# A change to a kernel

A Trainium2 kernel in raw Bass for eight cores. Each change is traced through the code before it is run; then its result is given, and at the end why.

## The inputs

The reference program's inputs, by name, type and shape, before any split over the cores:

~~~text
dense_ctx: float32 [1024, 16]
ids: int32 [1024, 32]
tbl_0: float32 [12500, 64]
tbl_1: float32 [125000, 64]
tbl_2: float32 [1250, 64]
tbl_3: float32 [125000, 64]
tbl_4: float32 [125000, 64]
tbl_5: float32 [1000, 64]
tbl_6: float32 [1250, 64]
tbl_7: float32 [1000, 64]
tbl_8: float32 [1250, 64]
tbl_9: float32 [1250, 64]
tbl_10: float32 [12500, 64]
tbl_11: float32 [1000, 64]
tbl_12: float32 [1000, 64]
tbl_13: float32 [1000, 64]
tbl_14: float32 [12500, 64]
tbl_15: float32 [1250, 64]
tbl_16: float32 [12500, 64]
tbl_17: float32 [1250, 64]
tbl_18: float32 [1250, 64]
tbl_19: float32 [1250, 64]
tbl_20: float32 [1250, 64]
tbl_21: float32 [12500, 64]
tbl_22: float32 [12500, 64]
tbl_23: float32 [1000, 64]
tbl_24: float32 [1000, 64]
tbl_25: float32 [12500, 64]
tbl_26: float32 [1000, 64]
tbl_27: float32 [1000, 64]
tbl_28: float32 [1000, 64]
tbl_29: float32 [1250, 64]
tbl_30: float32 [1250, 64]
tbl_31: float32 [1000, 64]
W_top1: float32 [208, 512]
b_top1: float32 [512]
W_top2: float32 [512, 256]
b_top2: float32 [256]
W_top3: float32 [256, 1]
L0_rec_w0: float32 [128, 1024]
L0_rec_b0: float32 [128]
L0_rec_w1: float32 [128, 2048]
L0_rec_b1: float32 [128]
~~~

## The kernel

This version passes the check below.

~~~python
from contextlib import ExitStack
import numpy as np
import concourse.bass as bass
from concourse import mybir
F32 = mybir.dt.float32
F32R = mybir.dt.float32r
I32 = mybir.dt.int32
ALU = mybir.AluOpType
ACT = mybir.ActivationFunctionType
AXIS = mybir.AxisListType
CORES = 8
P = 128
FIELDS = 32
DIM = 64
HID = 64
DIRECT = 64
OUT = HID + DIRECT
N = 512
SPT = N // DIM
HALF = FIELDS // 2
GATHERS = FIELDS * SPT // P
X_ROWS = 2 * FIELDS
GROUPS = P // FIELDS
RIGHTS = FIELDS // GROUPS
UNIT = RIGHTS // 2
LEFTS = HID // FIELDS
PLAIN = (0, 0)
SPLIT = ((0, UNIT), (1, 0), (1, UNIT))
NSPLIT = len(SPLIT)
PLAINS = UNIT // 2
MIXED = UNIT - PLAINS
FIRST = 1
OTHERS = slice(0, NSPLIT, 2)
LEFT0_STEP = 4
X_SLOTS = 3
OTHER_SLOTS = 2
STACK_SLOTS = 2
PAIR_TILES = 2
SPREAD = 2
ALONE = 2 * PAIR_TILES
SETS = ((2, 3, 4), (5, 6, 7))
SET_AT = (1, 8)
PAIR_ROWS = HALF * PAIR_TILES
STACK = 3 * PAIR_ROWS
FIRST_GATHERS = 14
EARLY_GATHERS = 21
EARLY_WRITES = 10
WRITE_AHEAD = 8
LATE = (0, 2, 3, 5, 7, 9, 11)
WARM = 7
KIND_ALONE = UNIT
KIND_STACK = UNIT + 1
FIRST_KINDS = UNIT + 1
KINDS = FIRST_KINDS + PAIR_TILES
def build(nc, ids, table, spreads, w0_pairs, w0_stacks, w1_blocks, W_top1, W_top2, columns, dense, out):
    S = dense.shape[1]
    DENSE = dense.shape[0]
    TILES = S // SPT
    H1, H2 = W_top1.shape[1], W_top2.shape[1]
    M1, M2 = H1 // P, H2 // P
    LOW = DIRECT + DENSE
    assert FIELDS * 2 == HID == DIM and HALF * SPT == P and TILES % PAIR_TILES == 0
    assert M1 == 2 * LEFTS and M2 == 2 and LOW <= P and EARLY_GATHERS + LATE[-1] == GATHERS * TILES
    x_dram = nc.dram_tensor("x_rows", (TILES, X_ROWS, N), F32, kind="Internal").ap()
    with ExitStack() as ctx:
        def sb(name, shape, dt=F32):
            return ctx.enter_context(nc.sbuf_tensor(name, shape, dt))
        def ps(name, shape):
            return ctx.enter_context(nc.psum_tensor(name, shape, F32))
        def sem(name):
            return ctx.enter_context(nc.semaphore(name))
        id_base = sb("id_base", [P, GATHERS * TILES + GATHERS], I32)
        table_rows = sb("table_rows", [P, GATHERS * TILES], I32)
        rows = sb("rows", [P, TILES, GATHERS, DIM])
        xrot = sb("xrot", [P, X_SLOTS, RIGHTS, N])
        xoth = sb("xoth", [P, OTHER_SLOTS, N])
        turns = sb("turns", [P, UNIT + 2, P])
        xt = sb("xt", [FIELDS, SPREAD, N])
        xlow = sb("xlow", [P, N])
        xhigh = sb("xhigh", [P, N])
        z0 = sb("z0", [P, UNIT, N])
        za = sb("za", [PAIR_TILES * FIELDS, N])
        za_early = sb("za_early", [FIELDS, SPREAD, N])
        zq = sb("zq", [P, N])
        zqh = sb("zqh", [P, N], F32R)
        zql = sb("zql", [P, N], F32R)
        zps = sb("zps", [P, STACK_SLOTS, N], F32R)
        zp = sb("zp", [P, PLAINS, N])
        zmh = sb("zmh", [P, MIXED, N], F32R)
        zml = sb("zml", [P, MIXED, N], F32R)
        z = sb("z", [P, NSPLIT, UNIT, N])
        zh = sb("zh", [P, NSPLIT, UNIT, N], F32R)
        zl = sb("zl", [P, NSPLIT, UNIT, N], F32R)
        sum_low = sb("sum_low", [P, S])
        sum_high = sb("sum_high", [P, S])
        w0 = sb("w0", [P, KINDS, OUT])
        wp = sb("wp", [P, PAIR_TILES, OUT], F32R)
        w1p = sb("w1p", [P, UNIT, OUT])
        w1mh = sb("w1mh", [P, MIXED, OUT], F32R)
        w1ml = sb("w1ml", [P, MIXED, OUT], F32R)
        w1h = sb("w1h", [P, NSPLIT, UNIT, OUT], F32R)
        w1l = sb("w1l", [P, NSPLIT, UNIT, OUT], F32R)
        cols = sb("cols", [P, columns.shape[1]])
        hA = sb("hA", [P, M1, S])
        hB = sb("hB", [P, M2, S])
        yrow = sb("yrow", [1, S])
        flat = z[:, :, :, :].rearrange("p i j n -> p i (j n)")
        w0_ab = flat[:, 1, 0:2 * FIRST_KINDS * OUT].rearrange("p (e k o) -> p e k o", e=2, k=FIRST_KINDS)
        w1s = flat[:, 2, 0:NSPLIT * UNIT * OUT].rearrange("p (i j o) -> p i j o", i=NSPLIT, j=UNIT)
        w0_st = hA[:, :, :].rearrange("p m s -> p (m s)").rearrange("p (e k o) -> p e k o", e=2, k=PAIR_TILES)
        flat_rows = rows[:, :, :, :].rearrange("p t g d -> p (t g d)")
        wA = flat_rows[:, 0:2 * H1].rearrange("p (k n) -> p k n", k=2)
        wB = flat_rows[:, 2 * H1:2 * H1 + M1 * H2].rearrange("p (m n) -> p m n", m=M1)
        x32 = zps[:, 0:SPREAD, :].bitcast(F32)
        bias0 = cols[:, 0:1]
        bias1 = cols[:, 1:2]
        biasA = cols[:, 2:2 + M1]
        biasB = cols[:, 2 + M1:2 + M1 + M2]
        wC = cols[:, 2 + M1 + M2:2 + M1 + 2 * M2]
        y0 = ps("y0", [P, N])
        other = ps("other", [P, N])
        y1 = ps("y1", [P, 2, N])
        topA = ps("topA", [P, LEFTS + MIXED, N])
        left = topA[:, 0:LEFTS, :]
        spread = [[y1[:, 0, :], y1[:, 1, :], topA[:, LEFTS, :], topA[:, LEFTS + 1, :]],
                  [y1[:, 1, :], topA[:, 1, :], y1[:, 1, :], topA[:, 1, :]]]
        turned = [y1[0:FIELDS, 0, :], y1[0:FIELDS, 1, :]]
        zm = topA[:, LEFTS:LEFTS + MIXED, :]
        def first_layer(t):
            return y1[:, 1, :] if t == 1 else y0[:]
        ids_in = sem("ids_in")
        rows_known = sem("rows_known")
        gathered = [sem(f"gathered{t}") for t in range(TILES)]
        x_written = [sem(f"x_written{t}") for t in range(TILES)]
        w0_in = sem("w0_in")
        cols_in = sem("cols_in")
        w1_in = [sem(f"w1_in{i}") for i in range(2)]
        w1p_in = sem("w1p_in")
        top_in = sem("top_in")
        w0_stack_in = sem("w0_stack_in")
        w0_folded = sem("w0_folded")
        stack_folded = sem("stack_folded")
        wp_high = sem("wp_high")
        wp_low = sem("wp_low")
        w1_high = sem("w1_high")
        w1_low = sem("w1_low")
        spreads_in = sem("spreads_in")
        x32_in = [sem(f"x32_in{t}") for t in range(SPREAD)]
        zeros_made = sem("zeros_made")
        t_spread = sem("t_spread")
        t_copied = sem("t_copied")
        x_spread = sem("x_spread")
        x_copied = sem("x_copied")
        x_first_in = [sem(f"x_first_in{s}") for s in range(X_SLOTS)]
        x_second_in = [sem(f"x_second_in{s}") for s in range(X_SLOTS)]
        other_in = [sem(f"other_in{s}") for s in range(OTHER_SLOTS)]
        other_ready = sem("other_ready")
        alone_in = [sem(f"alone_in{t}") for t in range(ALONE)]
        alone_made = sem("alone_made")
        alone_late_made = sem("alone_late_made")
        set_in = sem("set_in")
        set_made = sem("set_made")
        set_high = sem("set_high")
        set_low = sem("set_low")
        stack_in = [sem(f"stack_in{s}") for s in range(STACK_SLOTS)]
        left_ready = [sem(f"left_ready{i}") for i in range(LEFTS)]
        z0_made = sem("z0_made")
        plain_made = sem("plain_made")
        z_made = [sem(f"z_made{i}") for i in range(NSPLIT)]
        z_high = [sem(f"z_high{i}") for i in range(NSPLIT)]
        z_low = [sem(f"z_low{i}") for i in range(NSPLIT)]
        l0_done = sem("l0_done")
        plain_done = sem("plain_done")
        mixed_made = sem("mixed_made")
        mixed_high = sem("mixed_high")
        mixed_low = sem("mixed_low")
        mixed_high_done = sem("mixed_high_done")
        mixed_low_done = sem("mixed_low_done")
        w1m_high = sem("w1m_high")
        w1m_low = sem("w1m_low")
        high_done = [sem(f"high_done{i}") for i in range(NSPLIT)]
        low_done = [sem(f"low_done{i}") for i in range(NSPLIT)]
        direct_relu = sem("direct_relu")
        direct_summed = sem("direct_summed")
        last_relu = sem("last_relu")
        last_summed = sem("last_summed")
        hA_mm = sem("hA_mm")
        hA_ready = [sem(f"hA_ready{e}") for e in range(2)]
        hB_mm = sem("hB_mm")
        hB_ready = sem("hB_ready")
        y_mm = sem("y_mm")
        y_ready = sem("y_ready")
        y_out = sem("y_out")
        X_LOADS = GROUPS * 16
        OTHER_LOADS = GROUPS * 16
        STACK_LOADS = 3 * 16
        LEFT_PARTS = (2, 4)
        LOWER, UPPER = range(GROUPS // 2), range(GROUPS // 2, GROUPS)
        LAST = TILES - 1
        block = ctx.enter_context(nc.Block())
        def at_least(eng, s, value):
            if value > 0:
                eng.wait_ge(s, value)
        def view(ap, offset, dims):
            return bass.AP(ap.tensor, ap.offset + offset, [list(ap.ap[0])] + [list(d) for d in dims])
        def x_rows(t, row, dims):
            return bass.AP(x_dram.tensor, x_dram.offset + (t * X_ROWS + row) * N, [list(d) for d in dims])
        def set_pairs_before(k):
            return sum(len(s) for s in SETS[:k])
        def first_loads(t):
            return (t // X_SLOTS + (1 if t % X_SLOTS >= SPREAD else 0)) * X_LOADS
        def second_loads(t):
            return (t // X_SLOTS + 1) * X_LOADS
        def load_x(eng, t, halves, groups=range(GROUPS)):
            s = t % X_SLOTS
            for h in halves:
                for g in groups:
                    src = x_rows(t, RIGHTS * g + UNIT * h, [[N, FIELDS], [1, UNIT * N]])
                    eng.dma_start(
                        xrot[FIELDS * g:FIELDS * (g + 1), s, UNIT * h:UNIT * (h + 1), :].rearrange("p j n -> p (j n)"),
                        src).then_inc((x_second_in if h else x_first_in)[s], 16)
        def load_x32(eng, t, g):
            mine = slice(HALF * g, HALF * (g + 1))
            eng.dma_start(x32[mine, t, :].rearrange("f (s d) -> f s d", d=DIM), rows[:, t, g, :]).then_inc(x32_in[t], 16)
        def other_loads(t):
            return t // OTHER_SLOTS * OTHER_LOADS
        def load_alone(eng, t):
            g = FIELDS * (t - SPREAD)
            for part, row in ((xlow, 0), (xhigh, HALF)):
                eng.dma_start(part[g:g + FIELDS, :],
                              x_rows(t, row, [[N, FIELDS], [1, N]])).then_inc(alone_in[t], 16)
        def write_x(eng, t, copy):
            dst = x_rows(t, copy * FIELDS, [[DIM, P], [HALF * N, GATHERS], [1, DIM]])
            eng.dma_start(dst, rows[:, t, :, :]).then_inc(x_written[t], 16)
        def load_other(eng, t, groups=range(GROUPS)):
            for g in groups:
                eng.dma_start(xoth[FIELDS * g:FIELDS * (g + 1), t % OTHER_SLOTS, :],
                              x_rows(t, LEFT0_STEP * g, [[N, FIELDS], [1, N]])).then_inc(other_in[t % OTHER_SLOTS], 16)
        @block.gpsimd
        def _(pool):
            pool.wait_ge(ids_in, 16)
            nc.gpsimd.tensor_tensor(
                table_rows[:].rearrange("p (t g) -> p t g", g=GATHERS),
                id_base[:, 0:GATHERS * TILES].rearrange("p (t g) -> p t g", g=GATHERS),
                view(id_base[:], GATHERS * TILES, [[0, TILES], [1, GATHERS]]),
                ALU.add).then_inc(rows_known, 1)
            pool.wait_ge(rows_known, 1)
            def gather(n):
                t, g = divmod(n, GATHERS)
                pool.indirect_dma_start(
                    out=rows[:, t, g, :], out_offset=None, in_=table,
                    in_offset=bass.IndirectOffsetOnAxis(ap=table_rows[:, n:n + 1], axis=0),
                ).then_inc(gathered[t], 16)
            def low1(i, t):
                pool.wait_ge(z_high[i], t + 1)
                at_least(pool, low_done[i], t)
                nc.gpsimd.tensor_tensor(zl[:, i, :, :], z[:, i, :, :], zh[:, i, :, :].bitcast(F32),
                                        ALU.subtract).then_inc(z_low[i], 1)
            def products_alone_late():
                for t in range(SPREAD, ALONE):
                    pool.wait_ge(alone_in[t], 32)
                mine = slice(0, PAIR_TILES * FIELDS)
                nc.gpsimd.tensor_tensor(za[:], xlow[mine, :], xhigh[mine, :], ALU.mult).then_inc(alone_late_made, 1)
            def products_set(k):
                pool.wait_ge(set_in, 32 * set_pairs_before(k + 1))
                if k:
                    pool.wait_ge(set_high, k)
                    pool.wait_ge(set_low, k)
                mine = slice(0, PAIR_ROWS * len(SETS[k]))
                nc.gpsimd.tensor_tensor(zq[mine, :], xlow[mine, :], xhigh[mine, :], ALU.mult).then_inc(set_made, 1)
            def low_set(k):
                pool.wait_ge(set_high, k + 1)
                if k:
                    for s in range(STACK_SLOTS):
                        used = [n for n in range(SETS[0][0], SETS[k][0]) if n % STACK_SLOTS == s]
                        pool.wait_ge(stack_in[s], len(used) * STACK_LOADS)
                mine = slice(0, PAIR_ROWS * len(SETS[k]))
                nc.gpsimd.tensor_tensor(zql[mine, :], zq[mine, :], zqh[mine, :].bitcast(F32),
                                        ALU.subtract).then_inc(set_low, 1)
            def gather_late(t):
                if t < len(LATE):
                    for n in range(LATE[t - 1], LATE[t]):
                        gather(EARLY_GATHERS + n)
            for n in range(FIRST_GATHERS):
                gather(n)
            pool.wait_ge(x_copied, UNIT * SPREAD)
            for n in range(FIRST_GATHERS, EARLY_GATHERS):
                gather(n)
            low1(FIRST, 0)
            low1(0, 0)
            products_alone_late()
            low1(2, 0)
            for t in range(1, TILES):
                low1(0, t)
                if t in SET_AT:
                    products_set(SET_AT.index(t))
                gather_late(t)
                if t < LAST:
                    low1(1, t)
                if t in SET_AT:
                    low_set(SET_AT.index(t))
                if t < LAST:
                    low1(2, t)
        @block.sync
        def _(sp):
            sp.dma_start(id_base[:], ids).then_inc(ids_in, 16)
            def load_set(k):
                for m, n in enumerate(SETS[k]):
                    g = PAIR_ROWS * m
                    both = [[N, HALF], [X_ROWS * N, PAIR_TILES], [1, N]]
                    sp.dma_start(xlow[g:g + PAIR_ROWS, :], x_rows(PAIR_TILES * n, 0, both)).then_inc(set_in, 16)
                    sp.dma_start(xhigh[g:g + PAIR_ROWS, :], x_rows(PAIR_TILES * n, HALF, both)).then_inc(set_in, 16)
            def stack_pair(n):
                k = next(k for k, s in enumerate(SETS) if n in s)
                g = PAIR_ROWS * SETS[k].index(n)
                s = n % STACK_SLOTS
                sp.wait_ge(set_high, k + 1)
                sp.wait_ge(set_low, k + 1)
                if n > SETS[0][0] + 1:
                    sp.wait_ge(l0_done, PAIR_TILES * (n - 1))
                for part, source in enumerate((zqh, zqh, zql)):
                    sp.dma_start(zps[PAIR_ROWS * part:PAIR_ROWS * (part + 1), s, :].bitcast(F32),
                                 source[g:g + PAIR_ROWS, :].bitcast(F32)).then_inc(stack_in[s], 16)
            sp.wait_ge(gathered[0], 16 * GATHERS)
            sp.wait_ge(zeros_made, 2)
            load_x32(sp, 0, 0)
            for copy in range(2):
                write_x(sp, 0, copy)
            sp.wait_ge(gathered[1], 16 * GATHERS)
            for g in range(GATHERS):
                load_x32(sp, 1, g)
            for copy in range(2):
                write_x(sp, 1, copy)
            sp.wait_ge(gathered[2], 16 * GATHERS)
            for copy in range(2):
                write_x(sp, 2, copy)
            sp.wait_ge(x_written[0], 32)
            load_x(sp, 0, [1])
            sp.wait_ge(gathered[3], 16 * GATHERS)
            for copy in range(2):
                write_x(sp, 3, copy)
            sp.wait_ge(x_written[2], 32)
            load_other(sp, 2)
            load_x(sp, 2, [0])
            load_alone(sp, 2)
            sp.wait_ge(x_written[3], 32)
            load_alone(sp, 3)
            sp.wait_ge(x_written[1], 32)
            load_x(sp, 1, [1])
            load_x(sp, 2, [1])
            for t in range(4, EARLY_WRITES):
                sp.wait_ge(gathered[t], 16 * GATHERS)
                for copy in range(2):
                    write_x(sp, t, copy)
            for t in range(TILES):
                if EARLY_WRITES <= t + WRITE_AHEAD < TILES:
                    sp.wait_ge(gathered[t + WRITE_AHEAD], 16 * GATHERS)
                    for copy in range(2):
                        write_x(sp, t + WRITE_AHEAD, copy)
                n = t // PAIR_TILES + 1
                if t % PAIR_TILES == 0 and ALONE <= PAIR_TILES * n < TILES:
                    stack_pair(n)
                if t + X_SLOTS < TILES:
                    u = t + X_SLOTS
                    sp.wait_ge(x_written[u], 32)
                    sp.wait_ge(other_ready, u - OTHER_SLOTS + 1)
                    load_other(sp, u)
                    sp.wait_ge(plain_made, t + 1)
                    sp.wait_ge(mixed_made, t + 1)
                    sp.wait_ge(z_made[1], t + 1)
                    load_x(sp, u, [0])
                    sp.wait_ge(z_made[0], t + 1)
                    sp.wait_ge(z_made[2], t + 1)
                    load_x(sp, u, [1])
                if t + 1 in SET_AT:
                    k = SET_AT.index(t + 1)
                    for m in SETS[k]:
                        for u in range(PAIR_TILES * m, PAIR_TILES * (m + 1)):
                            sp.wait_ge(x_written[u], 32)
                    if k:
                        sp.wait_ge(set_made, k)
                    else:
                        sp.wait_ge(alone_late_made, 1)
                    load_set(k)
                if t == TILES - X_SLOTS:
                    for u in range(TILES):
                        sp.wait_ge(x_written[u], 32)
                    sp.dma_start(sum_low[DIRECT:LOW, :], dense).then_inc(top_in, 16)
                    sp.dma_start(wA[0:LOW, 0, :], W_top1[0:LOW, :]).then_inc(top_in, 16)
                    sp.dma_start(wA[:, 1, :], W_top1[LOW:LOW + OUT, :]).then_inc(top_in, 16)
                    sp.dma_start(wB, W_top2.rearrange("(m p) n -> p m n", p=P)).then_inc(top_in, 16)
            sp.wait_ge(y_ready, 1)
            sp.dma_start(out.rearrange("b a -> a b"), yrow[0:1, :]).then_inc(y_out, 16)
            sp.wait_ge(y_out, 16)
        @block.scalar
        def _(act):
            def place_other(t):
                act.wait_ge(other_in[t % OTHER_SLOTS], other_loads(t))
                act.wait_ge(z0_made, UNIT * t)
                nc.scalar.activation(other[:], xoth[:, t % OTHER_SLOTS, :], ACT.Copy).then_inc(other_ready, 1)
            def hidden_out(t, i):
                act.wait_ge(l0_done, t + 1)
                if i == 0:
                    at_least(act, plain_made, t)
                    at_least(act, mixed_made, t)
                    at_least(act, z_made[0], t)
                else:
                    at_least(act, z_made[1], t)
                    at_least(act, z_made[2], t)
                pieces = ((0, 0, HID), (HID, 0, HID)) if i == 0 else tuple(
                    (FIELDS * g, FIELDS * (1 - g % 2), FIELDS) for g in range(GROUPS))
                for dst, h, n in pieces:
                    nc.scalar.activation(left[dst:dst + n, i, :], first_layer(t)[DIRECT + h:DIRECT + h + n, :], ACT.Relu,
                                         bias=bias0[DIRECT + h:DIRECT + h + n, :]).then_inc(left_ready[i], 1)
            def direct_out(t):
                act.wait_ge(l0_done, t + 1)
                nc.scalar.activation(first_layer(t)[0:DIRECT, :], first_layer(t)[0:DIRECT, :], ACT.Relu,
                                     bias=bias0[0:DIRECT, :]).then_inc(direct_relu, 1)
            def last_out(t):
                act.wait_ge(low_done[NSPLIT - 1], t + 1)
                nc.scalar.activation(y1[:, t % 2, :], y1[:, t % 2, :], ACT.Relu, bias=bias1).then_inc(last_relu, 1)
            def round1(i, t):
                act.wait_ge(z_made[i], t + 1)
                at_least(act, high_done[i], t)
                at_least(act, z_low[i], t)
                nc.scalar.activation(zh[:, i, :, :], z[:, i, :, :], ACT.Copy).then_inc(z_high[i], 1)
            def round_mixed(t):
                act.wait_ge(mixed_made, t + 1)
                at_least(act, mixed_high_done, t)
                at_least(act, mixed_low, t)
                nc.scalar.activation(zmh[:], zm, ACT.Copy).then_inc(mixed_high, 1)
            def round_set(k):
                act.wait_ge(set_made, k + 1)
                if k:
                    for s in range(STACK_SLOTS):
                        used = [n for n in range(SETS[0][0], SETS[k][0]) if n % STACK_SLOTS == s]
                        act.wait_ge(stack_in[s], len(used) * STACK_LOADS)
                rows_of = slice(0, PAIR_ROWS * len(SETS[k]))
                nc.scalar.activation(zqh[rows_of, :], zq[rows_of, :], ACT.Copy).then_inc(set_high, 1)
            def copy_spread(t, j):
                act.wait_ge(x_spread, UNIT * t + j + 1)
                nc.scalar.activation(xrot[:, t, j, :], spread[t][j], ACT.Copy).then_inc(x_copied, 1)
            def copy_turned(t):
                act.wait_ge(t_spread, t + 1)
                nc.scalar.activation(xt[:, t, :], turned[t], ACT.Copy).then_inc(t_copied, 1)
            act.dma_start(cols[:], columns).then_inc(cols_in, 16)
            act.wait_ge(zeros_made, 1)
            act.dma_start(turns[0:FIELDS, :, :], spreads).then_inc(spreads_in, 16)
            act.wait_ge(ids_in, 16)
            nc.scalar.activation(hB[:, 0, 0:1], id_base[:, 0:1].bitcast(F32), ACT.Copy)
            act.dma_start(w0_ab, w0_pairs).then_inc(w0_in, 16)
            act.wait_ge(gathered[0], 16 * GATHERS)
            act.wait_ge(zeros_made, 2)
            load_x32(act, 0, 1)
            act.dma_start(w1p[:], w1_blocks[:, 0, :, :]).then_inc(w1p_in, 16)
            act.dma_start(w1s[:, FIRST, :, :], w1_blocks[:, 1 + FIRST, :, :]).then_inc(w1_in[0], 16)
            act.dma_start(w0_st, w0_stacks).then_inc(w0_stack_in, 16)
            act.dma_start(w1s[:, OTHERS, :, :], w1_blocks[:, 1 + OTHERS.start:1 + OTHERS.stop:OTHERS.step, :, :]).then_inc(w1_in[1], 16)
            for j in range(UNIT):
                copy_spread(0, j)
            copy_turned(0)
            act.wait_ge(w1p_in, 16)
            nc.scalar.activation(w1mh[:], w1p[:, PLAINS:UNIT, :], ACT.Copy).then_inc(w1m_high, 1)
            act.wait_ge(w1_in[0], 16)
            nc.scalar.activation(w1h[:, FIRST, :, :], w1s[:, FIRST, :, :], ACT.Copy).then_inc(w1_high, 1)
            act.wait_ge(stack_folded, 1)
            nc.scalar.activation(wp[0:STACK, :, :], w0[0:STACK, KIND_STACK:KINDS, :], ACT.Copy).then_inc(wp_high, 1)
            act.wait_ge(w1_in[1], 16)
            nc.scalar.activation(w1h[:, OTHERS, :, :], w1s[:, OTHERS, :, :], ACT.Copy).then_inc(w1_high, 1)
            act.wait_ge(cols_in, 16)
            hidden_out(0, 0)
            copy_spread(1, 0)
            copy_spread(1, 1)
            direct_out(0)
            copy_spread(1, 2)
            copy_spread(1, 3)
            copy_turned(1)
            act.wait_ge(x_copied, UNIT * SPREAD)
            hidden_out(0, 1)
            round_mixed(0)
            round1(FIRST, 0)
            round1(0, 0)
            place_other(2)
            round1(2, 0)
            hidden_out(1, 0)
            direct_out(1)
            hidden_out(1, 1)
            for t in range(1, TILES):
                round1(0, t)
                round1(1, t)
                round_mixed(t)
                if t + 2 < TILES:
                    place_other(t + 2)
                round1(2, t)
                if t in SET_AT:
                    round_set(SET_AT.index(t))
                if t + 1 < TILES:
                    direct_out(t + 1)
                    hidden_out(t + 1, 0)
                    hidden_out(t + 1, 1)
                last_out(t - 1)
            last_out(LAST)
            for m in range(0, M1, 2):
                act.wait_ge(hA_mm, m + 1)
                nc.scalar.activation(hA[:, m, :], topA[:, m, 0:S], ACT.Relu,
                                     bias=biasA[:, m:m + 1]).then_inc(hA_ready[0], 1)
            for m in range(M2):
                act.wait_ge(hB_mm, m + 1)
                nc.scalar.activation(hB[:, m, :], (y0 if m else other)[:, 0:S], ACT.Relu,
                                     bias=biasB[:, m:m + 1]).then_inc(hB_ready, 1)
            act.wait_ge(y_mm, 1)
            nc.scalar.activation(yrow[0:1, :], y1[0:1, 0, 0:S], ACT.Copy).then_inc(y_ready, 1)
        @block.vector
        def _(dve):
            def low_weights(units, n):
                dve.wait_ge(w1_high, n)
                nc.vector.tensor_tensor(w1l[:, units, :, :], w1s[:, units, :, :], w1h[:, units, :, :].bitcast(F32),
                                        ALU.subtract).then_inc(w1_low, 1)
            def low_stack():
                dve.wait_ge(wp_high, 1)
                mine = slice(PAIR_ROWS, 2 * PAIR_ROWS)
                nc.vector.tensor_tensor(wp[mine, :, :], w0[mine, KIND_STACK:KINDS, :], wp[mine, :, :].bitcast(F32),
                                        ALU.subtract).then_inc(wp_low, 1)
            def products_alone(t):
                dve.wait_ge(t_copied, t + 1)
                nc.vector.tensor_tensor(za_early[:, t, :], other[0:FIELDS, :], xt[:, t, :], ALU.mult).then_inc(alone_made, 1)
            def products0_start(t):
                dve.wait_ge(other_ready, t + 1)
                at_least(dve, l0_done, t)
                for j in range(UNIT):
                    dve.wait_ge(x_copied, UNIT * t + j + 1)
                    nc.vector.tensor_tensor(z0[:, j, :], other[:], xrot[:, t, j, :], ALU.mult).then_inc(z0_made, 1)
            def products0(t):
                s = t % X_SLOTS
                dve.wait_ge(x_first_in[s], first_loads(t))
                dve.wait_ge(other_ready, t + 1)
                dve.wait_ge(l0_done, t)
                nc.vector.tensor_tensor(z0[:], view(other[:], 0, [[0, UNIT], [1, N]]), xrot[:, s, 0:UNIT, :],
                                        ALU.mult).then_inc(z0_made, UNIT)
            def operands(unit, t):
                i, first = unit
                s = t % X_SLOTS
                dve.wait_ge(left_ready[i], (t + 1) * LEFT_PARTS[i])
                if first:
                    dve.wait_ge(x_second_in[s], second_loads(t))
                elif t < SPREAD:
                    dve.wait_ge(x_copied, UNIT * (t + 1))
                else:
                    dve.wait_ge(x_first_in[s], first_loads(t))
                return view(left[:, i, :], 0, [[0, UNIT], [1, N]]), xrot[:, s, first:first + UNIT, :]
            def products_plain(t):
                hidden, x = operands(PLAIN, t)
                at_least(dve, plain_done, t)
                nc.vector.tensor_tensor(zp[:], hidden[:, 0:PLAINS, :], x[:, 0:PLAINS, :], ALU.mult).then_inc(plain_made, 1)
            def products_mixed(t):
                hidden, x = operands(PLAIN, t)
                at_least(dve, mixed_low, t)
                nc.vector.tensor_tensor(zm, hidden[:, PLAINS:UNIT, :], x[:, PLAINS:UNIT, :],
                                        ALU.mult).then_inc(mixed_made, 1)
            def low_mixed(t):
                dve.wait_ge(mixed_high, t + 1)
                at_least(dve, mixed_low_done, t)
                nc.vector.tensor_tensor(zml[:], zm, zmh[:].bitcast(F32), ALU.subtract).then_inc(mixed_low, 1)
            def products1(i, t):
                hidden, x = operands(SPLIT[i], t)
                at_least(dve, z_low[i], t)
                nc.vector.tensor_tensor(z[:, i, :, :], hidden, x, ALU.mult).then_inc(z_made[i], 1)
            def low1(i, t):
                dve.wait_ge(z_high[i], t + 1)
                at_least(dve, low_done[i], t)
                nc.vector.tensor_tensor(zl[:, i, :, :], z[:, i, :, :], zh[:, i, :, :].bitcast(F32),
                                        ALU.subtract).then_inc(z_low[i], 1)
            def sum_direct(t):
                dve.wait_ge(direct_relu, t + 1)
                nc.vector.reduce_sum(sum_low[0:DIRECT, t * SPT:(t + 1) * SPT],
                                     first_layer(t)[0:DIRECT, :].rearrange("p (a d) -> p a d", d=DIM),
                                     axis=AXIS.X).then_inc(direct_summed, 1)
            def sum_last(t):
                dve.wait_ge(last_relu, t + 1)
                nc.vector.reduce_sum(sum_high[:, t * SPT:(t + 1) * SPT],
                                     y1[:, t % 2, :].rearrange("p (a d) -> p a d", d=DIM),
                                     axis=AXIS.X).then_inc(last_summed, 1)
            nc.vector.memset(turns[:], 0.0).then_inc(zeros_made, 1)
            nc.vector.memset(x32, 0.0).then_inc(zeros_made, 1)
            nc.vector.memset(zq[:], 0.0).then_inc(zeros_made, 1)
            dve.wait_ge(w0_in, 16)
            nc.vector.tensor_tensor(w0[:, 0:FIRST_KINDS, :], w0_ab[:, 0, :, :], w0_ab[:, 1, :, :], ALU.add).then_inc(w0_folded, 1)
            dve.wait_ge(w0_folded, 1)
            nc.vector.tensor_copy(w0[0:FIELDS, 0, :], w0_ab[0:FIELDS, 0, 0, :]).then_inc(w0_folded, 1)
            products0_start(0)
            products_alone(0)
            dve.wait_ge(w1m_high, 1)
            nc.vector.tensor_tensor(w1ml[:], w1p[:, PLAINS:UNIT, :], w1mh[:].bitcast(F32), ALU.subtract).then_inc(w1m_low, 1)
            low_weights(FIRST, 1)
            dve.wait_ge(w0_stack_in, 16)
            nc.vector.tensor_tensor(w0[:, KIND_STACK:KINDS, :], w0_st[:, 0, :, :], w0_st[:, 1, :, :],
                                    ALU.add).then_inc(stack_folded, 1)
            low_stack()
            low_weights(OTHERS, 2)
            products_plain(0)
            products_mixed(0)
            products0_start(1)
            products_alone(1)
            sum_direct(0)
            products1(FIRST, 0)
            products1(0, 0)
            low_mixed(0)
            dve.wait_ge(w1_low, 2)
            products1(2, 0)
            for t in range(1, TILES):
                if t + 1 < TILES:
                    products0(t + 1)
                sum_direct(t)
                products1(0, t)
                products_plain(t)
                if t > 1:
                    sum_last(t - 2)
                products1(1, t)
                products_mixed(t)
                products1(2, t)
                low_mixed(t)
            sum_last(LAST - 1)
            low1(1, LAST)
            low1(2, LAST)
            sum_last(LAST)
            for m in range(1, M1, 2):
                dve.wait_ge(hA_mm, m + 1)
                nc.vector.tensor_scalar(hA[:, m, :], topA[:, m, 0:S], biasA[:, m:m + 1], 0.0, op0=ALU.add,
                                        op1=ALU.max).then_inc(hA_ready[1], 1)
        @block.tensor
        def _(pe):
            def layer0(t):
                y = first_layer(t)
                if t == 1:
                    pe.wait_ge(t_copied, SPREAD)
                elif t:
                    last_used = 1 if t == 2 else t
                    for i in range(LEFTS):
                        pe.wait_ge(left_ready[i], last_used * LEFT_PARTS[i])
                    pe.wait_ge(direct_summed, last_used)
                for j in range(UNIT):
                    pe.wait_ge(z0_made, UNIT * t + j + 1)
                    nc.tensor.matmul(y, w0[:, j, :], z0[:, j, :], start=(j == 0), stop=False)
                if t < SPREAD:
                    pe.wait_ge(alone_made, t + 1)
                    mm = nc.tensor.matmul(y, w0[0:HALF, KIND_ALONE, :], za_early[0:HALF, t, :], start=False, stop=True)
                elif t < ALONE:
                    pe.wait_ge(alone_late_made, 1)
                    mine = slice(FIELDS * (t - SPREAD), FIELDS * (t - SPREAD) + HALF)
                    mm = nc.tensor.matmul(y, w0[mine, KIND_ALONE, :], za[mine, :], start=False, stop=True)
                else:
                    n = t // PAIR_TILES
                    s = n % STACK_SLOTS
                    pe.wait_ge(stack_in[s], len([m for m in range(SETS[0][0], n + 1) if m % STACK_SLOTS == s]) * STACK_LOADS)
                    mm = nc.tensor.matmul(y, wp[0:STACK, t % PAIR_TILES, :], zps[0:STACK, s, :], start=False, stop=True)
                mm.then_inc(l0_done, 1)
            def layer1_plain(t):
                at_least(pe, last_summed, t - 1)
                if t == 1:
                    for i in range(LEFTS):
                        pe.wait_ge(left_ready[i], (t + 1) * LEFT_PARTS[i])
                    pe.wait_ge(direct_summed, t + 1)
                pe.wait_ge(plain_made, t + 1)
                for j in range(PLAINS):
                    mm = nc.tensor.matmul(y1[:, t % 2, :], w1p[:, j, :], zp[:, j, :], start=(j == 0), stop=False)
                mm.then_inc(plain_done, 1)
            def mixed_highs(t):
                pe.wait_ge(mixed_high, t + 1)
                for j in range(MIXED):
                    for w in (w1mh, w1ml):
                        mm = nc.tensor.matmul(y1[:, t % 2, :], w[:, j, :], zmh[:, j, :], start=False, stop=False)
                mm.then_inc(mixed_high_done, 1)
            def mixed_lows(t):
                pe.wait_ge(mixed_low, t + 1)
                for j in range(MIXED):
                    mm = nc.tensor.matmul(y1[:, t % 2, :], w1mh[:, j, :], zml[:, j, :], start=False, stop=False)
                mm.then_inc(mixed_low_done, 1)
            def layer1_high(i, t):
                pe.wait_ge(z_high[i], t + 1)
                for j in range(UNIT):
                    for w in (w1h, w1l):
                        mm = nc.tensor.matmul(y1[:, t % 2, :], w[:, i, j, :], zh[:, i, j, :], start=False, stop=False)
                mm.then_inc(high_done[i], 1)
            def layer1_low(i, t):
                pe.wait_ge(z_low[i], t + 1)
                for j in range(UNIT):
                    mm = nc.tensor.matmul(y1[:, t % 2, :], w1h[:, i, j, :], zl[:, i, j, :], start=False,
                                          stop=(i == NSPLIT - 1 and j == UNIT - 1))
                mm.then_inc(low_done[i], 1)
            def spread_x(t):
                pe.wait_ge(x32_in[t], GATHERS * 16)
                if t:
                    pe.wait_ge(z0_made, UNIT * t)
                    pe.wait_ge(alone_made, t)
                nc.tensor.matmul(other[:], turns[:, 0, :], x32[:, t, :], start=True, stop=True).then_inc(other_ready, 1)
                for j in range(UNIT):
                    if t:
                        pe.wait_ge(x_copied, (2, 4, 5, 6)[j])
                    nc.tensor.matmul(spread[t][j], turns[:, 1 + j, :], x32[:, t, :], start=True, stop=True).then_inc(x_spread, 1)
                pe.wait_ge(x_copied, (1, 7)[t])
                nc.tensor.matmul(turned[t], turns[:, 1 + UNIT, 0:FIELDS], x32[:, t, :], start=True, stop=True).then_inc(t_spread, 1)
            pe.wait_ge(zeros_made, 3)
            pe.wait_ge(ids_in, 16)
            for _ in range(WARM):
                nc.tensor.matmul(y1[:, 1, :], zq[:, 0:OUT], zq[:], start=True, stop=True)
            pe.wait_ge(spreads_in, 16)
            spread_x(0)
            pe.wait_ge(w0_folded, 2)
            layer0(0)
            spread_x(1)
            pe.wait_ge(w1p_in, 16)
            layer1_plain(0)
            layer0(1)
            pe.wait_ge(w1m_low, 1)
            mixed_highs(0)
            pe.wait_ge(w1_low, 1)
            layer1_high(FIRST, 0)
            pe.wait_ge(w1_low, 2)
            layer1_high(0, 0)
            mixed_lows(0)
            layer1_low(FIRST, 0)
            layer1_high(2, 0)
            for t in range(1, TILES):
                if t + 1 == ALONE:
                    pe.wait_ge(wp_low, 1)
                if t + 1 < TILES:
                    layer0(t + 1)
                if t == 1:
                    layer1_low(0, 0)
                layer1_plain(t)
                layer1_low(2, t - 1)
                layer1_high(0, t)
                layer1_high(1, t)
                layer1_low(0, t)
                mixed_highs(t)
                layer1_high(2, t)
                mixed_lows(t)
                if t == LAST:
                    pe.wait_ge(top_in, 4 * 16)
                    pe.wait_ge(direct_summed, TILES)
                    pe.wait_ge(plain_made, TILES)
                    pe.wait_ge(mixed_low, TILES)
                    for i in range(NSPLIT):
                        pe.wait_ge(z_made[i], TILES)
                    for m in range(M1):
                        nc.tensor.matmul(topA[:, m, 0:S], wA[0:LOW, 0, m * P:(m + 1) * P], sum_low[0:LOW, :],
                                         start=True, stop=False)
                layer1_low(1, t)
            layer1_low(2, LAST)
            pe.wait_ge(last_summed, TILES)
            for m in range(M1):
                nc.tensor.matmul(topA[:, m, 0:S], wA[:, 1, m * P:(m + 1) * P], sum_high[:], start=False,
                                 stop=True).then_inc(hA_mm, 1)
            for a in range(M1):
                pe.wait_ge(hA_ready[a % 2], a // 2 + 1)
                for m in range(M2):
                    mm = nc.tensor.matmul((y0 if m else other)[:, 0:S], wB[:, a, m * P:(m + 1) * P], hA[:, a, :],
                                          start=(a == 0), stop=(a == M1 - 1))
                    if a == M1 - 1:
                        mm.then_inc(hB_mm, 1)
            for m in range(M2):
                pe.wait_ge(hB_ready, m + 1)
                mm = nc.tensor.matmul(y1[0:1, 0, 0:S], wC[:, m:m + 1], hB[:, m, :],
                                      start=(m == 0), stop=(m == M2 - 1))
            mm.then_inc(y_mm, 1)
def pair_fields():
    g, q = (a.reshape(P, 1) for a in np.unravel_index(np.arange(P), (GROUPS, FIELDS)))
    j = np.arange(UNIT).reshape(1, UNIT)
    left = np.broadcast_to((LEFT0_STEP * g + q) % FIELDS, (P, UNIT))
    right = (RIGHTS * g + j + q) % FIELDS
    r, tile = (a.reshape(P, 1) for a in np.unravel_index(np.arange(P) % PAIR_ROWS, (HALF, PAIR_TILES)))
    mine = (tile == np.arange(PAIR_TILES).reshape(1, PAIR_TILES)) & (np.arange(P).reshape(P, 1) < STACK)
    alone = q < HALF
    left = np.concatenate([left, np.where(alone, q, FIELDS), np.where(mine, r, FIELDS)], axis=1)
    right = np.concatenate([right, np.where(alone, q + HALF, FIELDS), np.where(mine, r + HALF, FIELDS)], axis=1)
    return left, right
def kernel(**inputs):
    import concourse.bacc as bacc
    from concourse.bass_utils import run_bass_kernel_spmd
    a = {name: np.asarray(value) for name, value in inputs.items()}
    ids, dense = a["ids"], a["dense_ctx"]
    B = ids.shape[0]
    S = B // CORES
    TILES = S // SPT
    tables = [a[f"tbl_{f}"] for f in range(FIELDS)]
    table = np.concatenate(tables, axis=0)
    starts = np.cumsum([0] + [t.shape[0] for t in tables[:-1]]).astype(np.int32)
    base = np.repeat(starts.reshape(GATHERS, HALF), SPT, axis=1).T
    def direct_first(w):
        return np.concatenate([w[HID:], w[:HID]], axis=0)
    w0 = direct_first(a["L0_rec_w0"]).reshape(OUT, FIELDS, FIELDS)
    w0 = np.pad(w0, ((0, 0), (0, 1), (0, 1))).transpose(1, 2, 0)
    left, right = pair_fields()
    both = np.stack([w0[left, right], w0[right, left]], axis=1)
    w0_pairs = np.ascontiguousarray(both[:, :, :FIRST_KINDS])
    w0_stacks = np.ascontiguousarray(both[:, :, FIRST_KINDS:])
    w1 = a["L0_rec_w1"].reshape(OUT, HID, FIELDS).transpose(1, 2, 0)
    g, q = (v.reshape(P, 1) for v in np.unravel_index(np.arange(P), (GROUPS, FIELDS)))
    j = np.arange(UNIT).reshape(1, UNIT)
    units = [w1[FIELDS * ((g + i) % LEFTS) + q, (RIGHTS * g + first + j + q) % FIELDS] for i, first in (PLAIN,) + SPLIT]
    w1_blocks = np.ascontiguousarray(np.stack(units, axis=1))
    m = np.arange(P)
    turned = [(LEFT0_STEP * (m // FIELDS) + m) % FIELDS] + [(RIGHTS * (m // FIELDS) + k + m) % FIELDS for k in range(UNIT)] + [(HALF + m) % FIELDS]
    spreads = np.stack([np.arange(FIELDS).reshape(FIELDS, 1) == f for f in turned], axis=1).astype(np.float32)
    W1 = a["W_top1"]
    W_top1 = np.concatenate([W1[:DIRECT], W1[DIRECT + OUT:], W1[DIRECT:DIRECT + OUT]], axis=0)
    W_top2 = np.ascontiguousarray(a["W_top2"])
    columns = np.concatenate([direct_first(a["L0_rec_b0"]).reshape(P, 1), a["L0_rec_b1"].reshape(P, 1),
                              a["b_top1"].reshape(-1, P).T, a["b_top2"].reshape(-1, P).T,
                              a["W_top3"].reshape(-1, P).T], axis=1)
    columns = np.ascontiguousarray(columns)
    maps = []
    for core in range(CORES):
        mine = slice(core * S, (core + 1) * S)
        by_row = ids[mine].reshape(TILES, SPT, GATHERS, HALF).transpose(3, 1, 0, 2).reshape(P, TILES * GATHERS)
        maps.append({"in_ids": np.ascontiguousarray(np.concatenate([by_row, base], axis=1)),
                     "in_table": table, "in_spreads": spreads, "in_w0": w0_pairs, "in_w0_stacks": w0_stacks, "in_w1": w1_blocks, "in_W_top1": W_top1,
                     "in_W_top2": W_top2, "in_columns": columns,
                     "in_dense": np.ascontiguousarray(dense[mine].T)})
    nc = bacc.Bacc("TRN2", target_bir_lowering=False)
    aps = {name: nc.dram_tensor(name, v.shape, mybir.dt.from_np(v.dtype), kind="ExternalInput").ap()
           for name, v in maps[0].items()}
    out = nc.dram_tensor("out_y", (S, 1), F32, kind="ExternalOutput").ap()
    build(nc, aps["in_ids"], aps["in_table"], aps["in_spreads"], aps["in_w0"], aps["in_w0_stacks"], aps["in_w1"], aps["in_W_top1"], aps["in_W_top2"],
          aps["in_columns"], aps["in_dense"], out)
    r = run_bass_kernel_spmd(nc, maps, core_ids=list(range(CORES)))
    return np.concatenate([r.results[core]["out_y"] for core in range(CORES)], axis=0)
~~~

## The check

Each version is built for the chip and then run in the instruction-level simulator with its race detector on. The run must end, and the outputs must be finite and agree with the reference within bounds. A version can fail by a data race, a semaphore race, a deadlock, NaN or inf, wrong values, a read of memory that it has not written, or a refusal by the build. The simulator fills memory that was never written with NaN and refuses most reads of bytes that still belong to an earlier tile. The race detector takes semaphore waits and drains, with what follows from them, as order. Queue order serves between TensorE's matmuls and transposes, except in the row-tile case below; on another engine it does not order a compute instruction's write after an earlier compute instruction's read, whatever the distance. It also counts as data races, when nothing orders them, two engines on one PSUM bank and 32-partition quadrant, reads included; two matmuls from different row tiles of one tiling mode into one bank and quadrant; and two Pool instructions in which different Q7 cores both read or both write the same 16 partitions, the cores being counted from each operand's start partition. A wait on an engine's compute instruction covers its earlier compute instructions. Most reads of SBUF or PSUM bytes last written under another tensor's name are refused, padding included.

## Change 1, to the kernel above

~~~diff
--- before.py
+++ after.py
@@ -39,12 +39,13 @@
 SPREAD = 2
 ALONE = 2 * PAIR_TILES
 SETS = ((2, 3, 4), (5, 6, 7))
-SET_AT = (1, 8)
+SET_AT = (2, 8)
 PAIR_ROWS = HALF * PAIR_TILES
 STACK = 3 * PAIR_ROWS
 FIRST_GATHERS = 14
 EARLY_GATHERS = 21
-EARLY_WRITES = 10
+EARLY_WRITES = 6
+SET_WRITES = 10
 WRITE_AHEAD = 8
 LATE = (0, 2, 3, 5, 7, 9, 11)
 WARM = 7
@@ -353,7 +354,7 @@
                 for copy in range(2):
                     write_x(sp, t, copy)
             for t in range(TILES):
-                if EARLY_WRITES <= t + WRITE_AHEAD < TILES:
+                if SET_WRITES <= t + WRITE_AHEAD < TILES:
                     sp.wait_ge(gathered[t + WRITE_AHEAD], 16 * GATHERS)
                     for copy in range(2):
                         write_x(sp, t + WRITE_AHEAD, copy)
@@ -365,23 +366,28 @@
                     sp.wait_ge(x_written[u], 32)
                     sp.wait_ge(other_ready, u - OTHER_SLOTS + 1)
                     load_other(sp, u)
+                    if t + 1 in SET_AT:
+                        k = SET_AT.index(t + 1)
+                        for m in SETS[k]:
+                            for u in range(PAIR_TILES * m, PAIR_TILES * (m + 1)):
+                                sp.wait_ge(x_written[u], 32)
+                        if k:
+                            sp.wait_ge(set_made, k)
+                        else:
+                            sp.wait_ge(alone_late_made, 1)
+                        load_set(k)
                     sp.wait_ge(plain_made, t + 1)
                     sp.wait_ge(mixed_made, t + 1)
                     sp.wait_ge(z_made[1], t + 1)
                     load_x(sp, u, [0])
+                    if t == 0:
+                        for w in range(EARLY_WRITES, SET_WRITES):
+                            sp.wait_ge(gathered[w], 16 * GATHERS)
+                            for copy in range(2):
+                                write_x(sp, w, copy)
                     sp.wait_ge(z_made[0], t + 1)
                     sp.wait_ge(z_made[2], t + 1)
                     load_x(sp, u, [1])
-                if t + 1 in SET_AT:
-                    k = SET_AT.index(t + 1)
-                    for m in SETS[k]:
-                        for u in range(PAIR_TILES * m, PAIR_TILES * (m + 1)):
-                            sp.wait_ge(x_written[u], 32)
-                    if k:
-                        sp.wait_ge(set_made, k)
-                    else:
-                        sp.wait_ge(alone_late_made, 1)
-                    load_set(k)
                 if t == TILES - X_SLOTS:
                     for u in range(TILES):
                         sp.wait_ge(x_written[u], 32)
~~~

### Trace

1. The diff, hunk by hunk.
 - Constants: `SET_AT` goes from (1, 8) to (2, 8); `EARLY_WRITES` from 10 to 6; new `SET_WRITES = 10`.
 - Sync, top of the tile loop: the write-ahead test uses `SET_WRITES`.
 - Sync, inside `if t + X_SLOTS < TILES`: the block that waits on `x_written[u]` and calls `load_set(k)` (`xlow`, `xhigh`, `set_in`) moves between `load_other(sp, u)` and the waits before `load_x(sp, u, [0])`.
 - Sync, at t = 0: new `gathered` waits and `write_x` for tiles 6 to 9 (`x_dram`, `x_written`).
 - The old block after the `if` is removed.

2. Numbers. GATHERS = 32·8/128 = 2. The assert `EARLY_GATHERS + LATE[-1] == GATHERS * TILES` gives 21 + 11 = 32, so TILES = 16. UNIT = 4, GROUPS = 4, X_LOADS = 64, X_SLOTS = 3. The guard `t + X_SLOTS < TILES` holds for t = 0 to 12. The set blocks fire at t = 1 and t = 7, both inside the guard, so the move loses no set.

3. Are all tiles of `x_dram` still written once? `for t in range(4, EARLY_WRITES)` writes 4 and 5. At t = 0 the new loop writes 6, 7, 8 and 9. The top of the loop writes t + 8 for t = 2 to 7, that is 10 to 15. All 16 are covered. The 21 early gathers complete tiles 0 to 9, so the new waits at t = 0 need no late gather.

4. Are the set loads issued after their rows are written? Set 0 needs tiles 4 to 9, waited on at t = 1 by `sp.wait_ge(x_written[u], 32)`. Set 1 needs 10 to 15; tile 15 is written at the top of t = 7, before its wait. `load_set(0)` waits on `alone_late_made`, which follows the last read of the alone rows in `xlow` and `xhigh`. `load_set(1)` waits on `set_made` 1, which covers `products_set(0)`.

5. Does the later first set leave a wait cycle? `stack_pair(2)` runs at sync t = 2 and waits on `set_high` and `set_low` 1. Pool runs `products_set(0)` and `low_set(0)` at its t = 2, and Scalar runs `round_set(0)` in its t = 2, after `round1(2, 2)` and before `direct_out(3)`. Those need `z_made[0]`, `z_made[1]` and `z_made[2]` of tile 2 and `load_other(4)`, which sync issues at t = 1, before `stack_pair(2)`. `layer0(4)`, which needs the stack, comes in the tensor loop at t = 3. On the intended data this has no cycle.

6. What is `u` after the moved block? The guard sets `u = t + X_SLOTS`, so u = 4 at t = 1. The moved block contains `for u in range(PAIR_TILES * m, PAIR_TILES * (m + 1))` in the same function scope. With SETS[0] = (2, 3, 4), the loop goes through 4, 5, 6, 7, 8, 9 and leaves u = 9. `load_set(k)` does not restore it, since its variables are its own. The next uses are `load_x(sp, u, [0])` and `load_x(sp, u, [1])`, so both load tile 9, not tile 4. Before the change the same loop stood after these uses, where the overwritten name had no later reader.

7. Where does tile 9 go? `s = t % X_SLOTS` gives slot 0, while tile 4 belongs in slot 1. Slot 0 received tile 3 at t = 0 from `load_x(sp, 3, [0])` and `load_x(sp, 3, [1])`. At t = 1 four more DMAs write the same bytes, `xrot[32g:32g+32, 0, 0:4, :]`.

8. Is the t = 1 write ordered against the t = 0 write and its readers? Sync waits before it on `plain_made` 2, `mixed_made` 2 and `z_made[1]` 2. These come from Vector's t = 1 trip, where the slots read are 1 (tile 1) and 2 (`products0(2)`). Vector first waits on `x_first_in[0]` for tile 3 in `products0(3)`, in its t = 2 trip. No wait behind sync's three waits covers completion of tile 3's first-half DMAs. The Trainium skill's page on DMA says that two DMAs on the same engine or queue are not ordered in their writes, and that the completion semaphore is the ordering available. So the two writes of slot 0 are unordered.

9. The reader is equally unprotected. `products0(3)` waits for `first_loads(3)` = (1 + 0)·64 = 64 on `x_first_in[0]` and reads `xrot[:, 0, 0:4, :]`. The tile 9 DMAs were permitted once Vector's t = 1 products were made. Nothing makes them wait for `products0(3)`, and a count of 64 does not require their completion. This is a read against an unordered write. `products_plain(3)` and `products_mixed(3)` have the same exposure.

10. The same wait has a counting defect: 64 increments from tile 3 and 64 from tile 9 both feed `x_first_in[0]`, so increments from different DMAs can meet the value 64. That is a semaphore race beside the data race.

11. What happens later to slot 1? `products0(4)`, in Vector's t = 3 trip, needs `first_loads(4)` = 64 on `x_first_in[1]`. The first half of slot 1 was never loaded: tile 1 came through `copy_spread`, and tile 4's load was displaced. The next load there is tile 7, at sync t = 4, behind `plain_made` 5, which Vector produces only after `products0(4)`. So the program also stops for ever, two Vector trips after the bad write. At t = 7 the same overwriting would turn tile 10 into 15.

12. Forecast by order of meeting. The overwritten `u` is certain on every schedule. Its first consequence is the pair of unordered accesses to `xrot` slot 0 at sync t = 1, against tile 3's load and against `products0(3)`. The ambiguous `x_first_in[0]` count accompanies it, and the deadlock at `products0(4)` follows later. The expected first report is a data race on `xrot`, with a hang as the next candidate if the detector's reports came only after the stop.

Verdict before the run: it fails with a data race (chance of passing: 2 in 100).

### Result

The version failed with a data race.

~~~text
RaceCondition: Single-core race (core 0)
WRITE(xrot) without proper synchronization with prior op WRITE(xrot) that updates x_second_in0 to 80, but this WRITE only waited on x_second_in0 >= 64. Both are SDMA packets (numbered per (queue, engine) ring, over the whole run, in the order their producers registered them): prior is packets on HWDGE queue of SP (qSPDynamicHW) engines 0,1,2,3,4,5,6,7,8,9,10,11,12,13,14,15 (#56 on engine 0); current is packets on HWDGE queue of SP (qSPDynamicHW) engines 0,1,2,3,4,5,6,7,8,9,10,11,12,13,14,15 (#74 on engine 0): same ring (engine 0), but no packet from #56 up to (not including) #74 carries DMB or [cut]
Prior Instruction I-382 :  SP DMACopy wait:S[z_made2]>=1 out=[dt.float32@xrot_set+2048:[[12288, 32], [1, 2048]]] in=[dt.float32@x_rows_set+100352:[[512, 32], [1, 2048]]] queue=qSPDynamicHW mode=Copy oob_is_err=True cce_op=AluOpType.bypass single_packet=False ant_dge_precooked=True  update:S[x_second_in0]+=16
Current Instruction I-414 :  SP DMACopy wait:S[z_made2]>=2 out=[dt.float32@xrot_set+2048:[[12288, 32], [1, 2048]]] in=[dt.float32@x_rows_set+296960:[[512, 32], [1, 2048]]] queue=qSPDynamicHW mode=Copy oob_is_err=True cce_op=AluOpType.bypass single_packet=False ant_dge_precooked=True  update:S[x_second_in0]+=16
~~~

## Trying a fix

Step 6 found it: the moved set loop overwrites `u`. The reported writes are `load_x(sp, u, [1])` at t = 0 and t = 1: offsets 100352 and 296960 are row 4 of tiles 3 and 9, both in slot 0. The loop needs its own name.

~~~diff
--- before.py
+++ after.py
@@ -370,6 +370,6 @@
                         k = SET_AT.index(t + 1)
                         for m in SETS[k]:
-                            for u in range(PAIR_TILES * m, PAIR_TILES * (m + 1)):
-                                sp.wait_ge(x_written[u], 32)
+                            for v in range(PAIR_TILES * m, PAIR_TILES * (m + 1)):
+                                sp.wait_ge(x_written[v], 32)
                         if k:
                             sp.wait_ge(set_made, k)
~~~

With `v` in the set loop, `load_x` takes tile 4 at t = 1 and tile 10 at t = 7, each in slot 1, so slot counts and waits match the original. No semaphore or buffer is added. The remaining risk is a cycle from the later first set: sync's t = 2 stack waits need only `load_other(4)` and work of tile 2 and `products0(3)`, all supplied by t = 1. A pass is likely. Chance of passing: 93 in 100.

The patched version passed the check.

The pass confirms that `load_x` must keep tile 4 at t = 1, and the rename cures the fault. The later first set and the split writes stay as the change made them, so nothing is given up. Resetting `u = t + X_SLOTS` after the set block would also serve. "need only `load_other(4)`" is false: `set_made` 1 also rests on `load_set(0)`. The patched version was not run on a chip.

## Why change 1 failed

A Python loop variable keeps its last value in the function's scope, and the loop formerly stood after both `load_x` calls. By the Trainium skill's DMA page, two DMAs on one queue are not ordered in their writes without a completion wait. A chip would be harmed (not run): slot 0 is overwritten, and `products0(4)` waits for 64 on `x_first_in[1]`, which no load supplies.

The trace in hindsight. Step 6 decided it. Step 8, "No wait behind sync's three waits covers completion of tile 3's first-half DMAs", leads to a false conclusion for that half: `write_x` for tiles 6 to 9 follows `load_x(sp, 3, [0])` on the same queue, and `x_written` 32 is awaited at t = 1. Both shapes use 16 engines, and by the DMA page each increment lands after that engine's earlier writes. Only tile 3's second half, issued after those writes, stayed open.

Step 10, "increments from different DMAs can meet the value 64", is false likewise: tile 3's four DMAs complete the 64 before tile 9's first half is issued, and later increments ordered after the counted ones are safe. Step 12 repeats it ("ambiguous `x_first_in[0]` count").

Step 9's read race at `products0(3)` and step 11's hang stand by the code, though the run reported neither. The last sentence of step 9 is false: `products_plain(3)` and `products_mixed(3)` come after `products0(4)` in Vector's t = 3 trip, so they are never reached.

To carry over. When a block is moved between an assignment and its later uses in one Python scope, check every loop variable in it against names still live below, and rework the slot and tile numbers with the value that the loop leaves.
